# Pool-engine ordering around the constant and zero-fill setup of a fused attention and mixture-of-experts layer

A Trainium2 kernel in raw Bass, reviewed for correctness before it was run.

## The reference

~~~python
import numpy as np
import jax
import jax.numpy as jnp
def _softmax(x, axis=-1):
    return jax.nn.softmax(x, axis=axis)
def _gelu(x):
    return jax.nn.gelu(x, approximate=True)
def _silu(x):
    return jax.nn.silu(x)
def _sigmoid(x):
    return jax.nn.sigmoid(x)
def _layernorm(x, axis=-1, eps=1e-05):
    m = jnp.mean(x, axis=axis, keepdims=True)
    v = jnp.var(x, axis=axis, keepdims=True)
    return (x - m) / jnp.sqrt(v + eps)
def _scatter_add(tgt, idx, src, axis=0):
    return tgt.at[idx].add(src)
def _segment_sum(src, seg, n):
    return jax.ops.segment_sum(src, seg, n)
kernel_name = 'mk_seq_preln_d1_jaxref_r8_1a4176'
def setup_inputs(seed: int=0):
    np.random.seed(seed)
    _w = jnp.asarray
    def _L0_attn_setup():
        import jax, jax.numpy as jnp
        import numpy as np
        NUM_HEADS = 8
        MAXLEN = 256
        NEG = -4294967295.0
        def silu(x):
            return x * jax.nn.sigmoid(x)
        key = jax.random.key(seed)
        ks = jax.random.split(key, 6)
        B, S, D = (4, 256, 128)
        std = 0.02
        return {'x': jax.random.normal(ks[0], (B, S, D), jnp.float32), 'Wq': jax.random.normal(ks[1], (D, D), jnp.float32) * std, 'Wk': jax.random.normal(ks[2], (D, D), jnp.float32) * std, 'Wv': jax.random.normal(ks[3], (D, D), jnp.float32) * std, 'Wu': jax.random.normal(ks[4], (D, D), jnp.float32) * std, 'rel_bias': jax.random.normal(ks[5], (2 * MAXLEN - 1, NUM_HEADS), jnp.float32) * std}
    _L0_attn_in = _L0_attn_setup()
    def _L0_ffn_setup():
        import jax, jax.numpy as jnp
        import numpy as np
        D_MODEL = 128
        HIDDEN = 512
        NUM_EXPERTS = 8
        TOP_K = 2
        key = jax.random.key(seed)
        k_x, k_g, k_in, k_out = jax.random.split(key, 4)
        bound_in = 1.0 / HIDDEN
        bound_out = 1.0 / D_MODEL
        x = jax.random.normal(k_x, (2, 256, D_MODEL), dtype=jnp.float32)
        w_gate = jax.random.uniform(k_g, (NUM_EXPERTS, D_MODEL), dtype=jnp.float32, minval=-D_MODEL ** (-0.5), maxval=D_MODEL ** (-0.5))
        w_in = jax.random.uniform(k_in, (NUM_EXPERTS, HIDDEN, D_MODEL), dtype=jnp.float32, minval=-bound_in, maxval=bound_in)
        w_out = jax.random.uniform(k_out, (NUM_EXPERTS, D_MODEL, HIDDEN), dtype=jnp.float32, minval=-bound_out, maxval=bound_out)
        return {'x': x, 'w_gate': w_gate, 'w_in': w_in, 'w_out': w_out}
    _L0_ffn_in = _L0_ffn_setup()
    _d = {'L0_attn_x': _L0_attn_in['x'], 'L0_attn_Wq': _L0_attn_in['Wq'], 'L0_attn_Wk': _L0_attn_in['Wk'], 'L0_attn_Wv': _L0_attn_in['Wv'], 'L0_attn_Wu': _L0_attn_in['Wu'], 'L0_attn_rel_bias': _L0_attn_in['rel_bias'], 'L0_ffn_w_gate': _L0_ffn_in['w_gate'], 'L0_ffn_w_in': _L0_ffn_in['w_in'], 'L0_ffn_w_out': _L0_ffn_in['w_out']}
    _x0 = _d['L0_attn_x']
    _d['L0_attn_x'] = jax.random.normal(jax.random.fold_in(jax.random.key(seed), 1), (4, 1024, 128), dtype=_x0.dtype)
    del _x0
    return _d
def reference(L0_attn_x, L0_attn_Wq, L0_attn_Wk, L0_attn_Wv, L0_attn_Wu, L0_attn_rel_bias, L0_ffn_w_gate, L0_ffn_w_in, L0_ffn_w_out):
    def _L0_attn_ref(x, Wq, Wk, Wv, Wu, rel_bias):
        import jax, jax.numpy as jnp
        import numpy as np
        NUM_HEADS = 8
        MAXLEN = 256
        NEG = -4294967295.0
        def silu(x):
            return x * jax.nn.sigmoid(x)
        B, S, D = x.shape
        H = NUM_HEADS
        hd = D // H
        Q = (x @ Wq).reshape(B, S, H, hd).transpose(0, 2, 1, 3)
        K = (x @ Wk).reshape(B, S, H, hd).transpose(0, 2, 1, 3)
        V = (x @ Wv).reshape(B, S, H, hd).transpose(0, 2, 1, 3)
        U = x @ Wu
        Q, K, V = (silu(Q), silu(K), silu(V))
        scores = jnp.einsum('bhsd,bhtd->bhst', Q, K)
        pos = jnp.arange(S)
        rel_idx = pos[:, None] - pos[None, :] + MAXLEN - 1
        bias = rel_bias[rel_idx]
        scores = scores + bias.transpose(2, 0, 1)[None]
        scores = scores / jnp.sqrt(jnp.asarray(hd, jnp.float32))
        causal = jnp.tril(jnp.ones((S, S), jnp.float32))
        scores = jnp.where(causal[None, None] == 0, NEG, scores)
        key_mask = jnp.sign(jnp.abs(K).sum(-1))
        scores = jnp.where(key_mask[:, :, None, :] == 0, NEG, scores)
        weights = silu(scores)
        attn = jnp.einsum('bhst,bhtd->bhsd', weights, V)
        attn = attn.transpose(0, 2, 1, 3).reshape(B, S, D)
        return attn * silu(U)
    def _L0_ffn_ref(x, w_gate, w_in, w_out):
        import jax, jax.numpy as jnp
        import numpy as np
        D_MODEL = 128
        HIDDEN = 512
        NUM_EXPERTS = 8
        TOP_K = 2
        B, S, D = x.shape
        E = w_in.shape[0]
        xt = x.reshape(-1, D)
        logits = (xt @ w_gate.T).astype(jnp.float32)
        top_logits, top_idx = jax.lax.top_k(logits, TOP_K)
        top_gates = jax.nn.softmax(top_logits, axis=-1).astype(x.dtype)
        gates = (jax.nn.one_hot(top_idx, E, dtype=x.dtype) * top_gates[..., None]).sum(axis=1)
        y = jnp.zeros_like(xt)
        for e in range(E):
            h = xt @ w_in[e].T
            y = y + gates[:, e:e + 1] * (h @ w_out[e].T)
        return y.reshape(B, S, D)
    x = L0_attn_x
    x = x + _L0_attn_ref(_layernorm(x, axis=-1), L0_attn_Wq, L0_attn_Wk, L0_attn_Wv, L0_attn_Wu, L0_attn_rel_bias)
    x = x + _L0_ffn_ref(_layernorm(x, axis=-1), L0_ffn_w_gate, L0_ffn_w_in, L0_ffn_w_out)
    return x
_drawn_inputs = setup_inputs
def setup_inputs(seed=0):
    import zlib
    import numpy as np
    out = dict(_drawn_inputs(seed))
    spreads = {}
    factors = {'L0_attn_Wq': 8.0,
     'L0_attn_Wk': 8.0,
     'L0_attn_Wv': 8.0,
     'L0_attn_Wu': 8.0,
     'L0_attn_rel_bias': 8.0,
     'L0_ffn_w_gate': 200.0,
     'L0_ffn_w_in': 200.0,
     'L0_ffn_w_out': 200.0}
    for name, (base, spread) in spreads.items():
        noise = np.random.default_rng([zlib.crc32(name.encode()), seed]).standard_normal(out[name].shape)
        drawn = base * np.exp(spread * noise) if base else spread * noise
        out[name] = jnp.asarray(drawn.astype(out[name].dtype))
    for name, factor in factors.items():
        out[name] = (out[name] * factor).astype(out[name].dtype)
    return out
~~~

## The kernel before

This version failed with a data race:

~~~text
RaceCondition: Serialization hazard (Pool instruction with Q7 core 4 writing SBUF partitions 64-79 then Pool instruction with Q7 core 0 writing SBUF partitions 64-79): the earlier instruction is Pool instruction #9 and engine Pool is only synchronized with Pool instructions through #7 when the current instruction issues; two Q7 cores both reading, or both writing, the same 16 SBUF partitions at the same time can corrupt data and hang the Pool engine (seen on trn2 hardware). Make the Pool engine wait for the earlier instruction's completion before it issues the current one.
Earlier instruction:
I-426 :  PL TensorScalarAffineSelect out=[dt.float32@ident_set:[[128, 128], [1, 128]]] in=[R[Pool_val_1065353216_427], dt.float32@ident_set:[[128, 128], [1, 128]]] base=0 pattern=[[-1, 128]] channel_multiplier=1 compare_op=AluOpType.not_equal fill_value=nan  update:S[consts]++1
Current instruction:
I-429 :  PL Memset out=[dt.float32@k_stack_set+524288:[[8192, 64], [2048, 4], [1, 1024]]] mode=Const constant=0  update:S[zeroed]++1
~~~

~~~python
from contextlib import ExitStack
import concourse.bass as bass
from concourse import mybir
P = 128
B, S, D = 4, 1024, 128
H, HD = 8, 16
E, HID = 8, 512
MAXLEN = 256
NEG = -4294967295.0
EPS = 1e-5
NT = S // P
QUADS = H // 4
BANK = 512
NEAR = P + MAXLEN
HC = HID // P
F32 = mybir.dt.float32
F32R = mybir.dt.float32r
BF16 = mybir.dt.bfloat16
ALU = mybir.AluOpType
ACT = mybir.ActivationFunctionType
AX = mybir.AxisListType.X
GROUPS = []
for _kb in range(NT):
    for _bank in range(S // BANK):
        _q0 = max(_kb * P, _bank * BANK)
        if _q0 < (_bank + 1) * BANK:
            GROUPS.append((_kb, _q0, (_bank + 1) * BANK - _q0))
NG = len(GROUPS)
LAST_IN_BANK0 = max(i for i, (_, q0, _) in enumerate(GROUPS) if q0 < BANK)
def plan_timeline():
    slots = [(None, [("stats1", 0)]), (None, [("norm1", 0)]), (None, [("T1", 0, 0), ("T1", 0, 1)]),
             (None, [("Q", 0, 0), ("Q", 0, 1), ("K", 0, 0), ("K", 0, 1), ("split", 0, 0), ("split", 0, 1)]),
             (None, [("VU", 0, i) for i in range(4)] + [("MASK", 0)] + [("FLIP", i) for i in range(H * NEAR // BANK)])]
    per = QUADS * NG
    for b in range(B):
        jobs = [[] for _ in range(per)]
        if b + 1 < B:
            n = b + 1
            jobs[0] += [("stats1", n)]
            jobs[2] += [("norm1", n)]
            jobs[3] += [("T1", n, 0), ("T1", n, 1)]
            jobs[4] += [("Q", n, 0), ("Q", n, 1)]
            jobs[5] += [("K", n, 0), ("K", n, 1)]
            jobs[6] += [("split", n, 0)]
            jobs[7] += [("split", n, 1)]
            jobs[6] += [("VU", n, 0)]
            jobs[7] += [("VU", n, 1)]
            jobs[8] += [("VU", n, 2)]
            jobs[9] += [("VU", n, 3)]
            jobs[10] += [("MASK", n)]
        if b > 0:
            n = b - 1
            jobs[0] += [("SEL", n, 0), ("SEL", n, 1)]
            jobs[2] += [("stats2", n)]
            jobs[4] += [("norm2", n)]
            jobs[5] += [("T2", n, 0), ("T2", n, 1)]
            jobs[6] += [("LOG", n)]
            for t in range(NT):
                for half in range(2):
                    jobs[per - 2 * NT + 2 * t + half] += [("FF", n, t, half)]
        else:
            for e in range(E):
                jobs[8 + 2 * e] += [("WT", e)]
                jobs[9 + 2 * e] += [("M", e)]
        slots += [((b, g // NG, g % NG), jobs[g]) for g in range(per)]
    n = B - 1
    slots += [(None, [("SEL", n, 0), ("SEL", n, 1)]), (None, [("stats2", n)]), (None, [("norm2", n)]),
              (None, [("T2", n, 0), ("T2", n, 1)]), (None, [("LOG", n)]),
              (None, [("FF", n, t, half) for t in range(NT) for half in range(2)])]
    return slots
TIMELINE = plan_timeline()
BANKED = ("T1", "Q", "K", "VU", "MASK", "SEL", "T2", "LOG", "FF", "WT", "M", "FLIP")
NUMBER = {}
for _group, _jobs in TIMELINE:
    for _j in _jobs:
        if _j[0] in BANKED:
            NUMBER[_j] = len(NUMBER)
def order(b, quad, g):
    return (b * QUADS + quad) * NG + g
def build(nc, x, Wq, Wk, Wv, Wu, rel_bias, w_gate, w_in, w_out, out):
    with ExitStack() as ctx:
        def sb(name, shape, dt=F32):
            return ctx.enter_context(nc.sbuf_tensor(name, shape, dt))
        def sem(name):
            return ctx.enter_context(nc.semaphore(name))
        xs = sb("xs", [P, B, NT, D])
        xn1 = sb("xn1", [P, NT, D])
        xn1T = sb("xn1T", [P, S])
        xn2 = sb("xn2", [P, NT, D])
        xn2T = sb("xn2T", [P, S])
        qk32 = [sb("q32", [P, S]), sb("k32", [P, S])]
        hi = [sb("q_hi", [P, S], F32R), sb("k_hi", [P, S], F32R)]
        lo = [sb("q_lo", [P, S], F32R), sb("k_lo", [P, S], F32R)]
        kabs = sb("kabs", [P, S], BF16)
        q_stack = sb("q_stack", [P, H // 2, S], F32R)
        k_stack = sb("k_stack", [P, H, S], F32R)
        vu = sb("vu", [P, 2, NT, 2 * D])
        v_pad = sb("v_pad", [P, 2, NT, H, 32])
        kmask = sb("kmask", [P, NT, H])
        wts = sb("wts", [P, 2, 4, BANK])
        bias_rev = wts[:].rearrange("p a j c -> p (a j c)")[:, 0:H * NEAR]
        oT = sb("oT", [P, QUADS, S])
        gated = xn2
        bias_near = sb("bias_near", [P, H, NEAR])
        far_row = sb("far_row", [P, H])
        far = sb("far", [P, H])
        ext = sb("ext", [H, BANK + MAXLEN])
        mm_e = sb("mm_e", [P, E, D])
        win_s = sb("win_s", [P, 2, HC, D])
        wout_s = sb("wout_s", [P, 2, HID])
        woutT = sb("woutT", [P, 2, HC, D])
        wq_s, wk_s, wvu_s = sb("wq_s", [P, D]), sb("wk_s", [P, D]), sb("wvu_s", [P, 2 * D])
        wg_s = sb("wg_s", [P, E])
        ident = sb("ident", [P, P])
        flip = sb("flip", [P, P])
        sel = sb("sel", [P, QUADS, H, HD])
        headsum = sb("headsum", [P, H], BF16)
        stats = sb("stats", [P, 2, NT, 6])
        mv = sb("mv", [P, 2, NT, 2])
        rstd = sb("rstd", [P, 2, NT])
        eps_t = sb("eps_t", [P, NT])
        mhalf = sb("mhalf", [P, NT])
        rank = sb("rank", [P, 1, E])
        lg = sb("lg", [P, 3, NT, E])
        pick = sb("pick", [P, 2, NT, E])
        top = sb("top", [P, 5, NT])
        gate2 = sb("gate2", [P, 2, NT])
        gates = sb("gates", [P, NT, E])
        ymix = sb("ymix", [P, 2, E, D])
        bias_dram = nc.dram_tensor("bias_dram", [H, BANK], F32, kind="Internal").ap()
        score = [ctx.enter_context(nc.psum_tensor(f"score{j}", [P, BANK], F32)) for j in range(4)]
        o_acc = [ctx.enter_context(nc.psum_tensor(f"o_acc{j}", [P, BANK], F32)) for j in range(2)]
        jobp = [ctx.enter_context(nc.psum_tensor(f"jobp{j}", [P, BANK], F32)) for j in range(2)]
        x_in = [sem(f"x_in{b}") for b in range(B)]
        w_qk_in, w_vu_in, w_g_in = sem("w_qk_in"), sem("w_vu_in"), sem("w_g_in")
        rb_in, far_in, ext_out, bias_in = sem("rb_in"), sem("far_in"), sem("ext_out"), sem("bias_in")
        win_in = [sem(f"win_in{i}") for i in range(2)]
        wout_in = [sem(f"wout_in{i}") for i in range(2)]
        stack_in = [sem(f"stack_in{q}") for q in range(QUADS)]
        stored = sem("stored")
        consts = sem("consts")
        zeroed = sem("zeroed")
        ext_set, ext_ready, far_ready = sem("ext_set"), sem("ext_ready"), sem("far_ready")
        averaged = sem("averaged")
        scaled = sem("scaled")
        normed1, normed2 = sem("normed1"), sem("normed2")
        filled = sem("filled")
        drained = [sem(f"drained{i}") for i in range(2)]
        kabs_ready = sem("kabs_ready")
        hi_ready, lo_ready = sem("hi_ready"), sem("lo_ready")
        v_ready = sem("v_ready")
        scored = [sem(f"scored{j}") for j in range(4)]
        biased = [sem(f"biased{j}") for j in range(4)]
        weighed = [sem(f"weighed{j}") for j in range(4)]
        pv_done = sem("pv_done")
        o_copied = [sem(f"o_copied{i}") for i in range(2)]
        x1_ready = sem("x1_ready")
        top_ready, tanh_ready, gates_ready = sem("top_ready"), sem("tanh_ready"), sem("gates_ready")
        tile_done = sem("tile_done")
        dve_step, pool_step = sem("dve_step"), sem("pool_step")
        def wait_filled(eng, job):
            eng.wait_ge(filled, NUMBER[job] + 1)
        def wait_drained(eng, job):
            n = NUMBER[job]
            eng.wait_ge(drained[n % 2], n // 2 + 1)
        def bank_of(job):
            return jobp[NUMBER[job] % 2]
        def drained_by(ins, job):
            ins.then_inc(drained[NUMBER[job] % 2], 1)
        block = ctx.enter_context(nc.Block())
        @block.sync
        def _(sp):
            def load_x(b):
                sp.dma_start(xs[:, b], x[b].rearrange("(t p) d -> p t d", p=P)).then_inc(x_in[b], 16)
            def load_expert(e):
                if e >= 2:
                    wait_filled(sp, ("M", e - 2))
                sp.dma_start(win_s[:, e % 2], w_in[e].rearrange("(c p) d -> p c d", p=P)).then_inc(win_in[e % 2], 16)
                sp.dma_start(wout_s[:, e % 2], w_out[e]).then_inc(wout_in[e % 2], 16)
            def load_stack(b, quad):
                for side, stack in ((0, q_stack), (1, k_stack)):
                    if b > 0 and side == 0:
                        for j in range(4):
                            sp.wait_ge(scored[j], order(b - 1, quad, NG - 1) + 1)
                    if b == 0 and side == 1:
                        sp.wait_ge(zeroed, 3)
                    sp.wait_ge(hi_ready, 4 * b + 2 * side + 2)
                    sp.wait_ge(lo_ready, 4 * b + 2 * side + 2)
                    for k in range(4):
                        part = (hi, lo)[(k % 2, k // 2)[side]][side]
                        for h in range(4 * quad, 4 * quad + 4):
                            row = 64 * (h % 2) + HD * k
                            sp.dma_start(stack[row:row + HD, h if side else h // 2, :].bitcast(F32),
                                         part[HD * h:HD * h + HD, :].bitcast(F32)).then_inc(stack_in[quad], 16)
            def store(b, half):
                sp.wait_ge(tile_done, NT * b + (NT // 2) * (half + 1))
                t0 = half * NT // 2
                sp.dma_start(out[b].rearrange("(t p) d -> p t d", p=P)[:, t0:t0 + NT // 2],
                             xs[:, b, t0:t0 + NT // 2]).then_inc(stored, 16)
            load_x(0)
            sp.dma_start(wq_s[:], Wq).then_inc(w_qk_in, 16)
            sp.dma_start(wk_s[:], Wk).then_inc(w_qk_in, 16)
            sp.dma_start(ext[:, BANK:BANK + MAXLEN], rel_bias[MAXLEN - 1:, :].rearrange("r h -> h r"),
                         allow_slow_non_contiguous=True).then_inc(rb_in, 16)
            sp.dma_start(far_row[:], rel_bias[2 * MAXLEN - 2:, :].to_broadcast([P, H])).then_inc(far_in, 16)
            sp.dma_start(wvu_s[:, 0:D], Wv).then_inc(w_vu_in, 16)
            sp.dma_start(wvu_s[:, D:], Wu).then_inc(w_vu_in, 16)
            sp.dma_start(wg_s[:], w_gate.rearrange("e d -> d e"), allow_slow_non_contiguous=True).then_inc(w_g_in, 16)
            sp.wait_ge(ext_ready, 1)
            sp.dma_start(bias_dram, ext[:, 0:BANK]).then_inc(ext_out, 16)
            sp.wait_ge(ext_out, 16)
            sp.dma_start(bias_rev.rearrange("p (h c) -> p h c", h=H),
                         bass.AP(bias_dram.tensor, 0, [[1, P], [BANK, H], [1, NEAR]])).then_inc(bias_in, 16)
            load_stack(0, 0)
            load_stack(0, 1)
            load_x(1)
            load_expert(0)
            load_expert(1)
            load_x(2)
            load_x(3)
            for e in range(2, E):
                load_expert(e)
            for b in range(1, B + 1):
                if b < B:
                    load_stack(b, 0)
                if b > 1:
                    store(b - 2, 0)
                if b < B:
                    load_stack(b, 1)
                if b > 1:
                    store(b - 2, 1)
            store(B - 1, 0)
            store(B - 1, 1)
            sp.wait_ge(stored, 16 * 2 * B)
        @block.gpsimd
        def _(pool):
            step = [0]
            def then_wait(ins):
                step[0] += 1
                ins.then_inc(pool_step, 1)
                pool.wait_ge(pool_step, step[0])
            pool.memset(eps_t[:], EPS).then_inc(consts, 1)
            pool.memset(mhalf[:], -0.5).then_inc(consts, 1)
            then_wait(pool.memset(ident[:], 0.0))
            pool.affine_select(out=ident[:], in_=ident[:], compare_op=ALU.not_equal, fill=1.0, base=0,
                               pattern=[[-1, P]], channel_multiplier=1).then_inc(consts, 1)
            for half in range(2):
                pool.memset(k_stack[64 * (1 - half):64 * (2 - half), half:H:2, :].bitcast(F32), 0.0).then_inc(zeroed, 1)
            pool.memset(v_pad[:], 0.0).then_inc(zeroed, 1)
            then_wait(pool.memset(headsum[:], 1.0))
            then_wait(pool.affine_select(out=headsum[:], in_=headsum[:], compare_op=ALU.is_ge, fill=0.0, base=0,
                                         pattern=[[-HD, H]], channel_multiplier=1))
            pool.affine_select(out=headsum[:], in_=headsum[:], compare_op=ALU.is_ge, fill=0.0, base=HD - 1,
                               pattern=[[HD, H]], channel_multiplier=-1).then_inc(consts, 1)
            then_wait(pool.memset(flip[:], 0.0))
            pool.affine_select(out=flip[:], in_=flip[:], compare_op=ALU.not_equal, fill=1.0, base=1 - P,
                               pattern=[[1, P]], channel_multiplier=1).then_inc(consts, 1)
            then_wait(pool.memset(sel[:], 0.0))
            for q in range(QUADS):
                pool.affine_select(out=sel[:, q], in_=sel[:, q], compare_op=ALU.not_equal, fill=1.0, base=32 * 4 * q,
                                   pattern=[[-32, H], [-1, HD]], channel_multiplier=1).then_inc(consts, 1)
            for e in range(E):
                pool.memset(rank[:, :, e:e + 1], float(E - e)).then_inc(consts, 1)
            def scale(b, ln):
                n = SCALES.index((b, ln))
                pool.wait_ge(averaged, n + 1)
                if n >= 1:
                    pb = [m for m, (_, l) in enumerate(SCALES[:n]) if l == ln]
                    if pb:
                        pool.wait_ge((normed1, normed2)[ln], len(pb))
                then_wait(pool.tensor_tensor(rstd[:, ln], mv[:, ln, :, 1], eps_t[:], ALU.add))
                pool.tensor_tensor(rstd[:, ln], rstd[:, ln], mhalf[:], ALU.pow).then_inc(scaled, 1)
            def split_lo(b, side):
                for half in range(2):
                    cols = slice(half * BANK, (half + 1) * BANK)
                    pool.wait_ge(hi_ready, 4 * b + 2 * side + half + 1)
                    pool.tensor_tensor(lo[side][:, cols], qk32[side][:, cols], hi[side][:, cols].bitcast(F32),
                                       ALU.subtract).then_inc(lo_ready, 1)
            def mask_v(b):
                wait_drained(pool, ("MASK", b))
                wait_drained(pool, ("VU", b, 3))
                wait_drained(pool, ("VU", b, 2))
                if b == 0:
                    pool.wait_ge(zeroed, 3)
                if b >= 2:
                    pool.wait_ge(pv_done, order(b - 1, 0, 0))
                pool.tensor_tensor(v_pad[:, b % 2, :, :, 0:HD],
                                   vu[:, b % 2, :, 0:D].rearrange("p t (h d) -> p t h d", h=H),
                                   kmask[:].unsqueeze(3).to_broadcast([P, NT, H, HD]), ALU.mult).then_inc(v_ready, 1)
            def add_attention(b, i):
                wait_drained(pool, ("SEL", b, i))
                ts = slice(i * NT // 2, (i + 1) * NT // 2)
                pool.tensor_tensor(xs[:, b, ts], xs[:, b, ts], gated[:, ts], ALU.add).then_inc(x1_ready, 1)
            def add_experts(b, t):
                wait_drained(pool, ("FF", b, t, 0))
                wait_drained(pool, ("FF", b, t, 1))
                y = ymix[:, t % 2]
                n = E // 2
                while n >= 1:
                    then_wait(pool.tensor_tensor(y[:, 0:n], y[:, 0:n], y[:, n:2 * n], ALU.add))
                    n //= 2
                pool.tensor_tensor(xs[:, b, t], xs[:, b, t], y[:, 0], ALU.add).then_inc(tile_done, 1)
            def jobs(i):
                for job in TIMELINE[i][1]:
                    kind = job[0]
                    if kind == "stats1":
                        scale(job[1], 0)
                    elif kind == "stats2":
                        scale(job[1], 1)
                    elif kind == "split":
                        split_lo(job[1], job[2])
                    elif kind == "MASK":
                        mask_v(job[1])
                    elif kind == "SEL":
                        add_attention(job[1], job[2])
                    elif kind == "FF" and job[3] == 1:
                        add_experts(job[1], job[2])
            for i in range(len(TIMELINE)):
                jobs(i)
        @block.tensor
        def _(pe):
            def scores(group):
                b, quad, g = group
                kb, q0, n = GROUPS[g]
                if g == 0:
                    pe.wait_ge(stack_in[quad], 16 * 32 * (b + 1))
                for j in range(4):
                    h = 4 * quad + j
                    if order(*group) > 0:
                        pe.wait_ge(weighed[j], order(*group))
                    pe.matmul(score[j][:, 0:n], k_stack[:, h, kb * P:(kb + 1) * P], q_stack[:, h // 2, q0:q0 + n],
                              start=True, stop=True).then_inc(scored[j], 1)
            def times_v(group):
                b, quad, g = group
                kb, q0, n = GROUPS[g]
                bank, c0 = q0 // BANK, q0 % BANK
                if g == 0 and quad == 0:
                    pe.wait_ge(v_ready, b + 1)
                if kb == 0 and b * QUADS + quad > 0:
                    pe.wait_ge(o_copied[bank], b * QUADS + quad)
                for j in range(4):
                    pe.wait_ge(weighed[j], order(*group) + 1)
                last_kb = LAST_IN_BANK0 if bank == 0 else NG - 1
                for j in range(4):
                    ins = pe.matmul(o_acc[bank][32 * j:32 * j + 32, c0:c0 + n], v_pad[:, b % 2, kb, 4 * quad + j, :],
                                    wts[:, order(*group) % 2, j, 0:n], start=(kb == 0), stop=(g == last_kb))
                ins.then_inc(pv_done, 1)
            def job_pe(job):
                kind, args = job[0], job[1:]
                if kind not in BANKED:
                    return
                n = NUMBER[job]
                bank = jobp[n % 2]
                if n >= 2:
                    pe.wait_ge(drained[n % 2], n // 2)
                if kind in ("T1", "T2"):
                    b, i = args
                    src, ready = (xn1, normed1) if kind == "T1" else (xn2, normed2)
                    if kind == "T1" and b == 0 and i == 0:
                        pe.wait_ge(consts, 3)
                    pe.wait_ge(ready, b + 1)
                    for k in range(4):
                        ins = pe.transpose(bank[:, k * P:(k + 1) * P], src[:, 4 * i + k, :], ident[:])
                elif kind in ("Q", "K"):
                    b, i = args
                    pe.wait_ge(w_qk_in, 32)
                    wait_drained(pe, ("T1", b, i))
                    ins = pe.matmul(bank[:], (wq_s if kind == "Q" else wk_s)[:], xn1T[:, i * BANK:(i + 1) * BANK],
                                    start=True, stop=True)
                elif kind == "VU":
                    b, i = args
                    pe.wait_ge(w_vu_in, 32)
                    for k in range(2):
                        t = 2 * i + k
                        ins = pe.matmul(bank[:, k * 2 * D:(k + 1) * 2 * D], xn1T[:, t * P:(t + 1) * P], wvu_s[:],
                                        start=True, stop=True)
                elif kind == "MASK":
                    if args[0] == 0:
                        pe.wait_ge(consts, 4)
                    pe.wait_ge(kabs_ready, 2 * (args[0] + 1))
                    for t in range(NT):
                        ins = pe.matmul(bank[:, t * H:(t + 1) * H], kabs[:, t * P:(t + 1) * P], headsum[:],
                                        start=True, stop=True)
                elif kind == "SEL":
                    b, i = args
                    if b == 0:
                        pe.wait_ge(consts, 5 + QUADS)
                    for bk in range(2):
                        pe.wait_ge(o_copied[bk], QUADS * (b + 1))
                    for k in range(4):
                        t = 4 * i + k
                        for q in range(QUADS):
                            ins = pe.matmul(bank[:, k * D:(k + 1) * D], oT[:, q, t * P:(t + 1) * P],
                                            sel[:, q].rearrange("p h d -> p (h d)"), start=(q == 0), stop=(q == QUADS - 1))
                elif kind == "LOG":
                    pe.wait_ge(w_g_in, 16)
                    wait_drained(pe, ("T2", args[0], 0))
                    wait_drained(pe, ("T2", args[0], 1))
                    for t in range(NT):
                        ins = pe.matmul(bank[:, t * E:(t + 1) * E], xn2T[:, t * P:(t + 1) * P], wg_s[:],
                                        start=True, stop=True)
                elif kind == "FF":
                    b, t, half = args
                    if b == 0 and t == 0:
                        wait_drained(pe, ("M", E - 1))
                        wait_drained(pe, ("M", E - 2))
                    ins = pe.matmul(bank[:], xn2T[:, t * P:(t + 1) * P],
                                    mm_e[:, half * E // 2:(half + 1) * E // 2, :].rearrange("p e d -> p (e d)"),
                                    start=True, stop=True)
                elif kind == "FLIP":
                    i = args[0]
                    pe.wait_ge(bias_in, 16)
                    pe.wait_ge(consts, 5)
                    ins = pe.matmul(bank[:], flip[:], bias_rev[:, i * BANK:(i + 1) * BANK], start=True, stop=True)
                elif kind == "WT":
                    e = args[0]
                    pe.wait_ge(wout_in[e % 2], 16 * (e // 2 + 1))
                    for c in range(HC):
                        ins = pe.transpose(bank[:, c * P:(c + 1) * P], wout_s[:, e % 2, c * P:(c + 1) * P], ident[:])
                elif kind == "M":
                    e = args[0]
                    pe.wait_ge(win_in[e % 2], 16 * (e // 2 + 1))
                    wait_drained(pe, ("WT", e))
                    for c in range(HC):
                        ins = pe.matmul(bank[:, 0:D], win_s[:, e % 2, c, :], woutT[:, e % 2, c, :],
                                        start=(c == 0), stop=(c == HC - 1))
                ins.then_inc(filled, 1)
            for i, (group, jobs) in enumerate(TIMELINE):
                if i + 1 < len(TIMELINE) and TIMELINE[i + 1][0] and group:
                    scores(TIMELINE[i + 1][0])
                for job in jobs:
                    job_pe(job)
                if i + 1 < len(TIMELINE) and TIMELINE[i + 1][0] and not group:
                    scores(TIMELINE[i + 1][0])
                if group:
                    times_v(group)
        @block.scalar
        def _(act):
            def weigh(group, j):
                b, quad, g = group
                kb, q0, n = GROUPS[g]
                if order(*group) == 0 and j == 0:
                    act.wait_ge(far_ready, 1)
                near = max(0, min(n, kb * P + NEAR - q0))
                if near:
                    act.wait_ge(biased[j], BIASED[order(*group)] + 1)
                else:
                    act.wait_ge(scored[j], order(*group) + 1)
                if order(*group) >= 2 and j == 0:
                    act.wait_ge(pv_done, order(*group) - 1)
                h = 4 * quad + j
                act.activation(wts[:, order(*group) % 2, j, 0:n], score[j][:, 0:n], ACT.Silu,
                               bias=far[:, h:h + 1], scale=HD ** -0.5).then_inc(weighed[j], 1)
            def job_act(job):
                kind, args = job[0], job[1:]
                if kind in ("T1", "T2"):
                    b, i = args
                    dst = xn1T if kind == "T1" else xn2T
                    wait_filled(act, job)
                    if b > 0 and kind == "T2" and i == 0:
                        wait_filled(act, ("FF", b - 1, NT - 1, 1))
                    if b > 0 and kind == "T1" and i == 0:
                        wait_filled(act, ("VU", b - 1, 3))
                    drained_by(act.copy(dst[:, i * BANK:(i + 1) * BANK], bank_of(job)[:]), job)
                elif kind in ("Q", "K"):
                    b, i = args
                    side = int(kind == "K")
                    wait_filled(act, job)
                    if b > 0 and i == 0:
                        act.wait_ge(lo_ready, 4 * b - 2 * (1 - side))
                        if side:
                            wait_filled(act, ("MASK", b - 1))
                    cols = slice(i * BANK, (i + 1) * BANK)
                    drained_by(act.activation(qk32[side][:, cols], bank_of(job)[:], ACT.Silu), job)
                    if side:
                        wait_drained(act, job)
                        act.activation(kabs[:, cols], qk32[1][:, cols], ACT.Abs).then_inc(kabs_ready, 1)
                elif kind == "VU":
                    b, i = args
                    wait_filled(act, job)
                    if b >= 2 and i == 0:
                        act.wait_ge(v_ready, b - 1)
                        wait_drained(act, ("SEL", b - 2, 1))
                        wait_drained(act, ("SEL", b - 2, 0))
                    drained_by(act.activation(vu[:, b % 2, 2 * i:2 * i + 2, :].rearrange("p t d -> p (t d)"),
                                              bank_of(job)[:], ACT.Silu), job)
                elif kind == "LOG":
                    b = args[0]
                    act.wait_ge(top_ready, b + 1)
                    act.activation(gate2[:, 0], top[:, 4], ACT.Tanh, scale=0.5).then_inc(tanh_ready, 1)
                elif kind == "WT":
                    e = args[0]
                    wait_filled(act, job)
                    if e >= 2:
                        wait_filled(act, ("M", e - 2))
                    drained_by(act.copy(woutT[:, e % 2].rearrange("p c d -> p (c d)"), bank_of(job)[:]), job)
                elif kind == "M":
                    wait_filled(act, job)
                    drained_by(act.copy(mm_e[:, args[0], :], bank_of(job)[:, 0:D]), job)
            for i in range(len(TIMELINE) + 1):
                group = TIMELINE[i][0] if i < len(TIMELINE) else None
                if group:
                    weigh(group, 0)
                if i > 0:
                    for job in TIMELINE[i - 1][1]:
                        job_act(job)
                if group:
                    for j in range(1, 4):
                        weigh(group, j)
        @block.vector
        def _(dve):
            step = [0]
            def then_wait(ins):
                step[0] += 1
                ins.then_inc(dve_step, 1)
                dve.wait_ge(dve_step, step[0])
            def add_bias(group):
                b, quad, g = group
                kb, q0, n = GROUPS[g]
                c0 = q0 - kb * P
                near = max(0, min(n, NEAR - c0))
                if near == 0:
                    return
                if order(*group) == 0:
                    for i in range(2):
                        wait_drained(dve, ("FLIP", H * NEAR // BANK - 1 - i))
                for j in range(4):
                    dve.wait_ge(scored[j], order(*group) + 1)
                    dve.tensor_tensor(score[j][:, 0:near], score[j][:, 0:near], bias_near[:, 4 * quad + j, c0:c0 + near],
                                      ALU.add).then_inc(biased[j], 1)
            def copy_outputs(group):
                b, quad, g = group
                if g not in (LAST_IN_BANK0, NG - 1):
                    return
                bank = int(g == NG - 1)
                dve.wait_ge(pv_done, order(*group) + 1)
                if b > 0:
                    wait_filled(dve, ("SEL", b - 1, 1))
                dve.tensor_copy(oT[:, quad, bank * BANK:(bank + 1) * BANK], o_acc[bank][:]).then_inc(o_copied[bank], 1)
            def job_dve(job):
                kind, args = job[0], job[1:]
                if kind in ("stats1", "stats2"):
                    b, ln = args[0], int(kind == "stats2")
                    if ln:
                        dve.wait_ge(x1_ready, 2 * (b + 1))
                    else:
                        dve.wait_ge(x_in[b], 16)
                    for t in range(NT):
                        ins = dve.bn_stats(stats[:, ln, t, :], xs[:, b, t, :])
                    then_wait(ins)
                    for t in range(NT):
                        ins = dve.bn_aggr(mv[:, ln, t, :], stats[:, ln, t, :])
                    ins.then_inc(averaged, 1)
                elif kind in ("norm1", "norm2"):
                    b, ln = args[0], int(kind == "norm2")
                    dve.wait_ge(scaled, SCALES.index((b, ln)) + 1)
                    if b > 0:
                        wait_filled(dve, (("T1", "T2")[ln], b - 1, 1))
                    dst = xn2 if ln else xn1
                    for t in range(NT):
                        ins = dve.tensor_scalar(dst[:, t, :], xs[:, b, t, :], mv[:, ln, t, 0:1], rstd[:, ln, t:t + 1],
                                                ALU.subtract, ALU.mult)
                    ins.then_inc((normed1, normed2)[ln], 1)
                elif kind == "split":
                    b, side = args
                    if b > 0 and side == 0:
                        for q in range(QUADS):
                            dve.wait_ge(stack_in[q], 16 * 32 * b)
                    for half in range(2):
                        cols = slice(half * BANK, (half + 1) * BANK)
                        wait_drained(dve, ("QK"[side], b, half))
                        dve.tensor_copy(hi[side][:, cols], qk32[side][:, cols]).then_inc(hi_ready, 1)
                elif kind == "MASK":
                    b = args[0]
                    wait_filled(dve, job)
                    if b > 0:
                        dve.wait_ge(v_ready, b)
                    drained_by(dve.tensor_scalar(kmask[:].rearrange("p t h -> p (t h)"), bank_of(job)[:, 0:NT * H],
                                                 0.0, None, ALU.not_equal), job)
                elif kind == "FLIP":
                    i = args[0]
                    wait_filled(dve, job)
                    drained_by(dve.tensor_copy(bias_near[:].rearrange("p h c -> p (h c)")[:, i * BANK:(i + 1) * BANK],
                                               bank_of(job)[:]), job)
                elif kind == "SEL":
                    b, i = args
                    wait_filled(dve, job)
                    if b > 0:
                        wait_filled(dve, ("T2", b - 1, 1))
                    ts = slice(i * NT // 2, (i + 1) * NT // 2)
                    drained_by(dve.tensor_tensor(gated[:, ts], bank_of(job)[:].rearrange("p (t d) -> p t d", d=D),
                                                 vu[:, b % 2, ts, D:], ALU.mult), job)
                elif kind == "LOG":
                    choose_experts(args[0], job)
                elif kind == "FF":
                    b, t, half = args
                    wait_filled(dve, job)
                    if NT * b + t >= 2 and half == 0:
                        dve.wait_ge(tile_done, NT * b + t - 1)
                    es = slice(half * E // 2, (half + 1) * E // 2)
                    drained_by(dve.tensor_tensor(ymix[:, t % 2, es], bank_of(job)[:].rearrange("p (e d) -> p e d", d=D),
                                                 gates[:, t, es].unsqueeze(2).to_broadcast([P, E // 2, D]), ALU.mult), job)
            def choose_experts(b, job):
                wide = lambda a: a.unsqueeze(2).to_broadcast([P, NT, E])
                wait_filled(dve, job)
                if b == 0:
                    dve.wait_ge(consts, 5 + QUADS + E)
                ins = dve.tensor_copy(lg[:, 0].rearrange("p t e -> p (t e)"), bank_of(job)[:, 0:NT * E])
                drained_by(ins, job)
                wait_drained(dve, job)
                for r in range(2):
                    then_wait(dve.tensor_reduce(top[:, r], lg[:, r], AX, ALU.max))
                    then_wait(dve.tensor_tensor(lg[:, 2], lg[:, r], wide(top[:, r]), ALU.is_equal))
                    then_wait(dve.tensor_tensor(lg[:, 2], lg[:, 2], rank[:].to_broadcast([P, NT, E]), ALU.mult))
                    then_wait(dve.tensor_reduce(top[:, 2 + r], lg[:, 2], AX, ALU.max))
                    then_wait(dve.tensor_tensor(pick[:, r], lg[:, 2], wide(top[:, 2 + r]), ALU.is_equal))
                    if r == 0:
                        then_wait(dve.scalar_tensor_tensor(lg[:, 1], pick[:, 0], -1e38, lg[:, 0], ALU.mult, ALU.add))
                dve.tensor_tensor(top[:, 4], top[:, 0], top[:, 1], ALU.subtract).then_inc(top_ready, 1)
                dve.wait_ge(tanh_ready, b + 1)
                then_wait(dve.tensor_scalar(gate2[:, 1], gate2[:, 0], -0.5, 0.5, ALU.mult, ALU.add))
                then_wait(dve.tensor_scalar(gate2[:, 0], gate2[:, 0], 0.5, 0.5, ALU.mult, ALU.add))
                for r in range(2):
                    then_wait(dve.tensor_tensor(pick[:, r], pick[:, r], wide(gate2[:, r]), ALU.mult))
                then_wait(dve.tensor_tensor(gates[:], pick[:, 0], pick[:, 1], ALU.add))
            then_wait(dve.memset(ext[:, 0:P - 1], NEG))
            then_wait(dve.memset(ext[:, P - 1 + MAXLEN:BANK], 0.0))
            dve.wait_ge(rb_in, 16)
            dve.tensor_scalar(ext[:, P - 1:P - 1 + MAXLEN], ext[:, BANK:BANK + MAXLEN],
                              ext[:, BANK + MAXLEN - 1:BANK + MAXLEN], None, ALU.subtract).then_inc(ext_ready, 1)
            dve.wait_ge(far_in, 16)
            dve.tensor_scalar(far[:], far_row[:], HD ** -0.5, None, ALU.mult).then_inc(far_ready, 1)
            for i in range(len(TIMELINE) + 1):
                if i > 0:
                    for job in TIMELINE[i - 1][1]:
                        job_dve(job)
                    if TIMELINE[i - 1][0]:
                        copy_outputs(TIMELINE[i - 1][0])
                if i + 1 < len(TIMELINE) and TIMELINE[i + 1][0]:
                    add_bias(TIMELINE[i + 1][0])
SCALES = [(j[1], int(j[0] == "stats2")) for _, jobs in TIMELINE for j in jobs if j[0] in ("stats1", "stats2")]
BIASED = {}
for _b in range(B):
    for _quad in range(QUADS):
        for _g, (_kb, _q0, _n) in enumerate(GROUPS):
            if _kb * P + NEAR > _q0:
                BIASED[order(_b, _quad, _g)] = len(BIASED)
_INS = ["L0_attn_x", "L0_attn_Wq", "L0_attn_Wk", "L0_attn_Wv", "L0_attn_Wu", "L0_attn_rel_bias",
        "L0_ffn_w_gate", "L0_ffn_w_in", "L0_ffn_w_out"]
def kernel(**inputs):
    import numpy as _np
    import concourse.bacc as _bacc
    from concourse import mybir as _mybir
    from concourse.bass_utils import run_bass_kernel_spmd as _run
    nc = _bacc.Bacc("TRN2", target_bir_lowering=False, num_devices=1)
    arrays, args = {}, []
    for name in _INS:
        a = _np.ascontiguousarray(inputs[name])
        arrays[f"in_{name}"] = a
        args.append(nc.dram_tensor(f"in_{name}", a.shape, _mybir.dt.from_np(a.dtype), kind="ExternalInput").ap())
    out = nc.dram_tensor("out_0", [B, S, D], _mybir.dt.float32, kind="ExternalOutput").ap()
    build(nc, *args, out)
    r = _run(nc, [arrays], core_ids=[0])
    return r.results[0]["out_0"]
~~~

## The change

The kernel runs a pre-norm layer, SiLU attention with relative bias followed by a top-2 mixture of experts. One static TIMELINE of slots is walked by every engine but SP, with hand-placed semaphores between them. The change makes the Pool engine wait for the identity build before it zeroes the halves of `k_stack`. It also waits after each half, so that memsets starting at partition 64 or covering half the partitions never overlap other Pool writes made by a different Q7 core.

~~~diff
--- before.py
+++ after.py
@@ -243,10 +243,12 @@
             pool.memset(mhalf[:], -0.5).then_inc(consts, 1)
             then_wait(pool.memset(ident[:], 0.0))
             pool.affine_select(out=ident[:], in_=ident[:], compare_op=ALU.not_equal, fill=1.0, base=0,
                                pattern=[[-1, P]], channel_multiplier=1).then_inc(consts, 1)
+            pool.wait_ge(consts, 3)
             for half in range(2):
                 pool.memset(k_stack[64 * (1 - half):64 * (2 - half), half:H:2, :].bitcast(F32), 0.0).then_inc(zeroed, 1)
+                pool.wait_ge(zeroed, half + 1)
             pool.memset(v_pad[:], 0.0).then_inc(zeroed, 1)
             then_wait(pool.memset(headsum[:], 1.0))
             then_wait(pool.affine_select(out=headsum[:], in_=headsum[:], compare_op=ALU.is_ge, fill=0.0, base=0,
                                          pattern=[[-HD, H]], channel_multiplier=1))
~~~

## The check

The check is the build for the chip, then a run in the instruction-level simulator with its race detector on. The run must end, and the outputs must be finite and agree with the reference within bounds. The ways it can end:

A. it passes
B. a data race: two accesses to the same memory (SBUF, PSUM or DRAM) that nothing orders, a PSUM bank conflict among them
C. a semaphore race: a wait that different increments can meet, or an increment or clear that is not ordered with a wait and can change what the wait sees
D. deadlock or hang: instructions wait on each other for ever, whether the build finds the cycle, the simulator stops, or the run times out
E. NaN or inf turns up in an output or on the way
F. wrong values: finite, but they differ from the reference by more than the check allows
G. a read of memory that was never written or still holds another tile's data, or an access out of bounds
H. the build refuses the kernel: no space, an operand or instruction that the hardware rules do not allow, or a check of the builder such as low-precision accumulation
I. the chip stops the program with an error

## The review, before the run

**The edit itself.** The reported hazard was core 4 (from a 128-partition instruction) against core 0 (from a memset starting at partition 64). The Trainium skill's GPSIMD Engine Reference says consecutive Pool instructions are not a barrier between cores, so a wait is the right cure.
- `pool.wait_ge(consts, 3)` needs all three increments issued so far (`eps_t`, `mhalf`, `ident`). The fourth comes later in Pool order, so nothing else can meet it.
- `pool.wait_ge(zeroed, half + 1)` orders half 0 before half 1, and half 1 before `v_pad`.
- Every other Pool instruction starts at partition 0 and covers 128 partitions, so no second pair of this kind exists.
- `zeroed` still totals 3, which is what SP and `mask_v` wait for.

**Prelude, found safe.**
- The `ext` columns 0..126, 127..382 and 383..511 are all written before `ext_ready`.
- `bias_rev` reads at most index 510 of 512.
- The layer-norm chain `averaged`, `scaled`, `normed1` is ordered.
- `hi`/`lo` go through `hi_ready` and `lo_ready`. The stack rows and the zeroed rows are disjoint.
- `w_qk_in` is waited at its full 32.
- `drained` is raised by both ACT and DVE, but PE fills job n only after job n-2 is drained, so counts are unambiguous.

**Job numbers.** T1 are 0–1, Q 2–3, K 4–5, VU 6–9, MASK 10, FLIP 11–16. The prelude is slots 0–4, VU/MASK/FLIP all sit in slot 4, and group (0,0,0) is slot 5.

**DVE at the prelude boundary.** At loop index i, DVE runs the jobs of slot i-1 and then `add_bias(TIMELINE[i + 1][0])`. At i=4 it has done the slot 3 splits and enters `add_bias((0,0,0))`. There `near` is min(512, 384) = 384, so it does not return early.

With order 0 it executes `wait_drained(dve, ("FLIP", H * NEAR // BANK - 1 - i))`. FLIP 5 is number 16, so it needs `drained[0] >= 9`. The increments for 10, 12, 14 and 16 come from MASK and FLIP in `job_dve`, which DVE emits at i=5. ACT can supply at most five (0, 2, 4, 6, 8). DVE waits for its own later instructions.

**ACT at the same boundary.** At i=5 ACT calls `weigh(group, 0)` before the slot 4 jobs. That waits for `biased[0] >= 1`, which only the blocked `add_bias` raises. The VU drains come after it in ACT's order.

**PE at the same boundary.** In slot 4 `group` is None, so PE runs the jobs first and `scores` afterwards. VU 0 and VU 1 pass. VU 2 is number 8 and waits for `drained[0] >= 4`, which needs ACT to drain VU 0. So PE never reaches `scores((0,0,0))`, and `scored[0]` stays 0.

This is a second cycle: PE needs ACT, ACT needs DVE's bias, and DVE's bias needs PE's scores. It would hold even without the FLIP wait. Pool stops in `mask_v(0)` on the MASK drain, and SP stops at `load_expert(2)` on M 0. No engine can move.

**Steady state.** Inside the group slots, PE issues `scores(i+1)` before `jobs(i)`, so the one-slot lookahead works. Only the step from slot 4 to slot 5 reverses that order. The old version stopped on the Pool hazard during setup, so its failure says nothing about this point.

**Numerics.** The hi/lo split covers all four products, `sel` maps row 32j+d to head 4q+j, and causal NEG goes through SiLU to zero. The products, the matmuls with `sel` and the SiLU of the scores are not reached.

Least trusted place: the DVE call `add_bias(TIMELINE[i + 1][0])` at i=4, with its FLIP wait. An earlier race in the prelude is the only rival, and none was found.

A 2%, B 3%, C 1%, D 91%, E 0.5%, F 1%, G 0.5%, H 0.5%, I 0.5%.

Forecast: D.

## The result

The version deadlocked.

~~~text
DeadlockException: Deadlock detected!
simulate(): machine quiescent with 17 timeline(s) still parked — deadlock:
  core 0 I-146: parked on SemWait { wait: SyncWait { sync_type: semaphore, id: 127, ant_name: Some("filled"), wait_mode: sem_ge_imm, wait_value: Some(29), wait_reg: None }, receive_overhead_ns: 0 }
  core 0 I-3096: parked on SemWait { wait: SyncWait { sync_type: semaphore, id: 138, ant_name: Some("biased0"), wait_mode: sem_ge_imm, wait_value: Some(1), wait_reg: None }, receive_overhead_ns: 8 }
  core 0 I-3098: parked on DeviceAcquire { device: Engine { engine: Activation, component: WAIT_STAGE }, role: OTHER, parts: DeviceParts { mask: 65535, mode: 0 } }
  core 0 I-3100: parked on DeviceAcquire { device: Engine { engine: Activation, component: WAIT_STAGE }, role: OTHER, parts: DeviceParts { mask: 65535, mode: 0 } }
  core 0 I-3102: parked on DeviceAcquire { device: Engine { engine: Activation, component: WAIT_STAGE }, role: OTHER, parts: DeviceParts { mask: 65535, mode: 0 } }
  core 0 I-3104: parked on DeviceAcquire { device: Engine { engine: Activation, component: WAIT_STAGE }, role: OTHER, parts: DeviceParts { mask: 65535, mode: 0 } }
  core 0 I-3106: parked on DeviceAcquire { device: Engine { engine: Activation, component: WAIT_STAGE }, role: OTHER, parts: DeviceParts { mask: 65535, mode: 0 } }
  core 0 I-3108: parked on DeviceAcquire { device: Engine { engine: Activation, component: WAIT_STAGE }, role: OTHER, parts: DeviceParts { mask: 65535, mode: 0 } }
  core 0 I-3110: parked on DeviceAcquire { device: Engine { engine: Activation, component: WAIT_STAGE }, role: OTHER, parts: DeviceParts { mask: 65535, mode: 0 } }
  core 0 I-3112: parked on DeviceAcquire { device: Engine { engine: Activation, component: WAIT_STAGE }, role: OTHER, parts: DeviceParts { mask: 65535, mode: 0 } }
  core 0 I-4167: parked on SemWait { wait: SyncWait { sync_type: semaphore, id: 128, ant_name: Some("drained0"), wait_mode: sem_ge_imm, wait_value: Some(9), wait_reg: None }, receive_overhead_ns: 11 }
  core 0 I-475: parked on SemWait { wait: SyncWait { sync_type: semaphore, id: 128, ant_name: Some("drained0"), wait_mode: sem_ge_imm, wait_value: Some(6), wait_reg: None }, receive_overhead_ns: 8 }
  core 0 I-892: parked on SemWait { wait: SyncWait { sync_type: semaphore, id: 128, ant_name: Some("drained0"), wait_mode:
~~~

## The repair

A later version passed the same check. Against the failing version:

~~~diff
--- before.py
+++ after.py
@@ -499,16 +499,18 @@
                 elif kind == "M":
                     wait_filled(act, job)
                     drained_by(act.copy(mm_e[:, args[0], :], bank_of(job)[:, 0:D]), job)
-            for i in range(len(TIMELINE) + 1):
-                group = TIMELINE[i][0] if i < len(TIMELINE) else None
+            for i, (group, jobs) in enumerate(TIMELINE):
                 if group:
                     weigh(group, 0)
-                if i > 0:
+                if i > 0 and TIMELINE[i - 1][0]:
                     for job in TIMELINE[i - 1][1]:
                         job_act(job)
                 if group:
                     for j in range(1, 4):
                         weigh(group, j)
+                else:
+                    for job in jobs:
+                        job_act(job)
         @block.vector
         def _(dve):
             step = [0]
@@ -632,12 +634,14 @@
                               ext[:, BANK + MAXLEN - 1:BANK + MAXLEN], None, ALU.subtract).then_inc(ext_ready, 1)
             dve.wait_ge(far_in, 16)
             dve.tensor_scalar(far[:], far_row[:], HD ** -0.5, None, ALU.mult).then_inc(far_ready, 1)
-            for i in range(len(TIMELINE) + 1):
-                if i > 0:
+            for i, (group, jobs) in enumerate(TIMELINE):
+                if i > 0 and TIMELINE[i - 1][0]:
                     for job in TIMELINE[i - 1][1]:
                         job_dve(job)
-                    if TIMELINE[i - 1][0]:
-                        copy_outputs(TIMELINE[i - 1][0])
+                    copy_outputs(TIMELINE[i - 1][0])
+                if not group:
+                    for job in jobs:
+                        job_dve(job)
                 if i + 1 < len(TIMELINE) and TIMELINE[i + 1][0]:
                     add_bias(TIMELINE[i + 1][0])
 SCALES = [(j[1], int(j[0] == "stats2")) for _, jobs in TIMELINE for j in jobs if j[0] in ("stats1", "stats2")]
~~~

## Which parts matter

Each of these was run through the same check:

- only the part of the repair at lines 502 to 506 (from `for i in range(len(TIMELINE) + 1):`) of the failing version: deadlocked, as before
- only the part of the repair at lines 635 to 640 (from `for i in range(len(TIMELINE) + 1):`) of the failing version: deadlocked, as before
- the repair without its part at lines 512 to 512 (from `@block.vector`) of the failing version: deadlocked, as before
- the repair without its part at lines 635 to 640 (from `for i in range(len(TIMELINE) + 1):`) of the failing version: deadlocked, as before

## Why

**The fault.** It lies outside the edited Pool lines, where the prelude meets the first attention group. TIMELINE slots 0–4 have group `None`, and slot 5 is (0,0,0). The ACT and DVE loops do a slot's jobs one trip late, at `for job in TIMELINE[i - 1][1]:`. PE does slot 4's jobs in slot 4, and only then issues `scores` for slot 5.

**Numbers.** T1 are 0–1, Q 2–3, K 4–5, VU 6–9, MASK 10 and FLIP 11–16. Even numbers raise `drained[0]`.

**DVE waits for itself.** At i=4 DVE does slot 3's splits, then calls `add_bias` for slot 5. Order is 0 and `near` is min(512, 384) = 384, so it runs `wait_drained(dve, ("FLIP", H * NEAR // BANK - 1 - i))`. FLIP 5 is number 16, which needs 16 // 2 + 1 = 9. That is the printed `drained0` wait with value 9. The drains of 10, 12, 14 and 16 come from DVE's own jobs at i=5, later in its stream.

**A second cycle crosses three engines.**
- At i=5 ACT issues `weigh(group, 0)`, which waits for `biased[0] >= 1` (printed), ahead of slot 4's VU drains.
- PE fills VU 0 and VU 1. VU 2 is number 8 and needs `drained[0] >= 4`, so it needs ACT's drain of VU 0. PE therefore never reaches MASK, FLIP or `scores`.
- DVE cannot raise `biased[0]` without those.

**The other parked waits fit.** `drained0` at 6 is Pool in `mask_v(0)`, since 10 // 2 + 1 = 6. `filled` at 29 is SP in `load_expert(2)`: M 0 is number 28. The ACT entries on WAIT_STAGE are on the same engine as the parked `biased0` wait.

**The repair.** Both loops now do a `None` slot's jobs in that slot's own trip and keep the one-trip delay only after a group slot.
- On ACT, VU is drained at i=4, before `weigh` at i=5, so PE can go on through MASK, FLIP and `scores`.
- On DVE, MASK and FLIP are drained at i=4, before `add_bias`, so the FLIP increments that `add_bias` waits for now stand earlier in its own stream; the wait itself stays.

The order of jobs within each engine is unchanged. Only their place relative to `weigh` and `add_bias` at the 4-to-5 boundary moves. No wait was removed, so this is a cure, and the repaired version passed.

**What the partial runs decide.**
- The repair without lines 635–640 has the whole ACT part and the old DVE loop. It still deadlocked, so DVE's order is enough to stop the kernel.
- Lines 635–640 alone have the new DVE loop and the old ACT loop. They deadlocked too, so ACT's order is also enough: ACT waits for bias, DVE for MASK to be filled, PE for ACT's VU drain.
- The repair without line 512, and lines 502–506 alone, both leave ACT with no code for the jobs of `None` slots. The first of the two, which has the new DVE loop, shows that the `else` must go with the guard; the second also keeps the old DVE loop, which stops the kernel anyway. Neither tests the reordering by itself.

**What has nothing to do with it.** The added Pool waits are not in the cycle. Pool went past them to `mask_v(0)`, and SP went past `sp.wait_ge(zeroed, 3)`. No Pool hazard was reported, and the repaired version keeps these waits. Dropping the `+ 1` from the loop range only follows from the new form, as the last slot is a `None` slot.

**Not settled.** The message is cut off at I-892, so PE's wait value is read from the code. The partial runs print no parked instructions, so their cycles are read from the code as well. The earlier version has the same loops but stopped on the Pool hazard first; that it would have deadlocked without the hazard stop is not run.

## On a chip

It would hang on a chip too: DVE's queue would hold a semaphore wait that cannot be satisfied without its own later instructions. This rests on the code and on the Trainium skill's Debugging Trainium Hangs page, which lists unsatisfiable semaphore waits as a cause of kernel hangs; no chip run is shown.

## The review in hindsight

The review was right in letter and in cause. The deciding step was to leave the edited Pool lines and number the jobs, then set each engine's stream side by side at slots 4 and 5: "DVE waits for its own later instructions." It predicted `drained0` at 9, `biased0` at 1, Pool on the MASK drain and SP on M 0, and the message shows all four.

Its claim that a second cycle "would hold even without the FLIP wait" is supported by the run of lines 635–640 alone. There DVE no longer meets the FLIP wait before its own drains, and ACT's order still stops the kernel. Its prediction that PE parks at VU 2 on `drained[0] >= 4` can be neither confirmed nor denied, because the message is cut there. The chain of counts contains no real error.

## What to carry to other kernels

When a change removes an early failure, trace the code that now runs for the first time, not only the edited lines. In a software pipeline whose engines lag or lead by a slot, write out each engine's order where the prelude meets the steady state, and check for every wait where its increments stand: those from the same engine must come earlier in its stream, and those from another engine must not come after a wait that leads back to this one. Two engines with the same lag can each close a cycle, so curing one may leave the other: here each one-engine part of the repair still deadlocked.
